# A change to a kernel

A Trainium2 kernel in raw Bass. Each change is traced through the code before it is run; then its result is given, and at the end why.

## The inputs

The reference program's inputs, by name, type and shape:

~~~text
x: float32 [1250, 512]
src: int32 [41250]
dst: int32 [41250]
edge_attr_8: float32 [41250, 8]
L0_gnn_ln_g: float32 [512]
L0_gnn_ln_b: float32 [512]
L0_gnn_Wq: float32 [512, 512]
L0_gnn_bq: float32 [512]
L0_gnn_Wk: float32 [512, 512]
L0_gnn_bk: float32 [512]
L0_gnn_Wv: float32 [512, 512]
L0_gnn_bv: float32 [512]
L0_gnn_W1: float32 [512, 512]
L0_gnn_b1: float32 [512]
L0_gnn_W2: float32 [512, 512]
L0_gnn_b2: float32 [512]
L0_mix_Wq: float32 [512, 512]
L0_mix_bq: float32 [512]
L0_mix_Wk: float32 [512, 512]
L0_mix_bk: float32 [512]
L0_mix_Wv: float32 [512, 512]
L0_mix_bv: float32 [512]
L0_mix_Wp: float32 [512, 512]
L0_mix_bp: float32 [512]
~~~

## The kernel

This version passes the check below. Parts that the changes do not touch are left out, as marked.

~~~python
import concourse.bass as bass
from concourse import mybir
from contextlib import ExitStack
F32 = mybir.dt.float32
BF16 = mybir.dt.bfloat16
I32 = mybir.dt.int32
U32 = mybir.dt.uint32
ALU = mybir.AluOpType
ACT = mybir.ActivationFunctionType
AX = mybir.AxisListType
N, D, H = 1250, 512, 8
HD = D // H
E = 41250
P = 128
NT = 10
NP = NT * P
LAST = N - (NT - 1) * P
# ... lines 18 to 20 left out
SCALE = HD ** -0.5
# ... lines 22 to 27 left out
HALO = 65
WIN = HALO + CJ
RING = 11
X = 110
COLS = N + X
CELLS = NP * COLS
FAR = 4.0e6
EMPTY = 1.2345678
BIG = 2.0 ** 126
FLOOR = -9.0e37
SLOTS = 16
AHEAD = tuple(57 * k + 85 for k in range(NCH))
EDGE = tuple(min(a, N) for a in AHEAD[:-1]) + (COLS,)
PARTS = tuple(-(-(b - a) // 57) for a, b in zip((0,) + EDGE, EDGE))
GROUPS = ((0, 512), (512, 512), (1024, COLS - 1024))
READY = (10, 19, 22)
NW = 3 * NT
NU = NW * 4
# ... lines 46 to 51 stand in the diff
    return PIECES[j][1] * P
def blocks(g):
    d0, n = GROUPS[g]
    return ((0, P, 8), (P, LAST, 9), (N - d0, X, None)) if g == 2 else tuple((i * P, P, d0 // P + i) for i in range(4))
def emptied(k):
    return 16 * sum(PARTS[k % 4:k + 1:4])
class Count:
    def __init__(self, eng, sem):
        self.eng, self.sem, self.n = eng, sem, 0
    def inc(self, instruction):
        instruction.then_inc(self.sem, 1)
        self.n += 1
    def link(self, instruction):
        self.inc(instruction)
        self.eng.wait_ge(self.sem, self.n)
TAU = []
for _j, (_t0, _n) in enumerate(PIECES):
    TAU += [("x", _j, k) for k in range(KC)]
# ... lines 70 to 84 left out
def gps_layer(nc, x, src, dst, w_edge, ln_g, ln_b, Wq, bq, Wk, bk, Wv, bv, W1, b1, W2, b2,
              mWq, mbq, mWk, mbk, mWv, mbv, mWp, mbp, out):
    ctx = ExitStack()
    with ctx:
        ctx.enter_context(nc.allow_non_contiguous_dma(reason="columns of biases; rows of edges"))
        def sb(name, shape, dt=F32):
            return ctx.enter_context(nc.sbuf_tensor(name, shape, dt))
        def sem(name):
            return ctx.enter_context(nc.semaphore(name))
# ... lines 94 to 96 left out
        kv_rows = dram("kv_rows", [N, 2 * D])
        q_rows = dram("q_rows", [NP, D])
        state = dram("state", [NP, SW])
        XRES = sb("XRES", [P, NT, D])
        KT = sb("KT", [P, KC, N])
# ... lines 102 to 114 left out
        iota = sb("iota", [P, P])
# ... lines 116 to 122 left out
        eps_c = sb("eps_c", [P, 1])
        MV = sb("MV", [P, NT, 2])
        stat = sb("stat", [P, 6])
        sq = sb("sq", [P, 2, NT])
        r1 = sb("r1", [P, NT])
        r2 = sb("r2", [P, NT])
        v2 = sb("v2", [P, NT])
        shift = sb("shift", [P, NT])
        gain = sb("gain", [P, NT])
        viol = sb("viol", [QL, 12])
        flag = sb("flag", [1, 1], I32)
        top = sb("top", [QL, 2, SLOTS])
        e_idx = sb("e_idx", [QL, SLOTS], U32)
        w_idx = sb("w_idx", [QL, SLOTS], U32)
        wx = sb("wx", [QL, SLOTS, H])
        xd = sb("xd", [X, NT], U32)
        MX = [sb(f"MX{g}", [P, NT, H]) for g in range(3)]
        DG = [sb(f"DG{g}", [P, NT, H]) for g in range(3)]
        den = sb("den", [P, NT, H])
        nmx = sb("nmx", [P, 4, 2])
# ... lines 143 to 155 stand in the diff
        slot = [ar(2048 * i, 2048).rearrange("p (k n) -> p k n", k=KC) for i in range(4)]
        xnT = ar(8192, 5120).rearrange("p (k n) -> p k n", k=KC)
        x2T = [ar(13312 + 2048 * i, 2048).rearrange("p (k n) -> p k n", k=KC) for i in range(2)]
        ta = ar(17408, 2048).rearrange("p (t d) -> p t d", t=4)
        stg = [ar(19520 + 512 * i, 512) for i in range(2)]
        KM = [ar(13312 + 512 * i, 512) for i in range(2)]
        VM = [ar(14336 + 520 * i, 520).rearrange("p (h c) -> p h c", h=H) for i in range(2)]
        zK = ar(19520, 512)
        eK = ar(20032, 512)
        eQ = [ar(17408 + 1024 * i, 512) for i in range(2)]
        rQ = [ar(17920 + 1024 * i, 512) for i in range(2)]
        valT = ar(8192, 2048).rearrange("p (k n) -> p k n", k=KC)
        W1T = ar(10240, 2048).rearrange("p (k n) -> p k n", k=KC)
        rec = [ar(13312 + 512 * i, 512) for i in range(2)]
        sWq, sWk, sWv, sMq = slot
        sMk, sMv, sMp, sW1 = slot[0], slot[1], slot[2], slot[3]
        sW2, W12 = slot[0], slot[1]
        kvBD = ar(12288, 512).rearrange("p (k n) -> p k n", k=KC)
        ksBD = ar(12800, 512).rearrange("p (k n) -> p k n", k=KC)
        iota_i = ar(20544, 330).bitcast(I32)
# ... lines 176 to 186 left out
        cell = QMN[0:QL, 4660:4990].rearrange("p (k j) -> p k j", k=NCH)
        oneslot = QMN[0:QL, 0:SLOTS * X].rearrange("p (s x) -> p s x", s=SLOTS)
        oc1 = QMN[0:QL, 4000:4160].rearrange("p (c s) -> p c s", c=NT)
        cum = QMN[0:QL, 4160:4320].rearrange("p (c s) -> p c s", c=NT)
        slm = QMN[0:QL, 4320:4480].rearrange("p (c s) -> p c s", c=NT)
        dmx = QMN[0:QL, 4480:4640].rearrange("p (c s) -> p c s", c=NT)
        tot = QMN[0:QL, 3040:3050]
        adj = QMN[0:QL, 3056:3066]
        sW = V[0:QL, 0:4, :].rearrange("p t d -> p (t d)")[:, 0:NCH * WIN].bitcast(I32).rearrange("p (k w) -> p k w", w=WIN)
        dW = V[0:QL, 4:8, :].rearrange("p t d -> p (t d)")[:, 0:NCH * WIN].bitcast(I32).rearrange("p (k w) -> p k w", w=WIN)
        dwin = KT[0:QL, 0:2, :].rearrange("p k n -> p (k n)")[:, 0:NCH * WIN].rearrange("p (k w) -> p k w", w=WIN)
        dtmp = KT[0:QL, 2:4, :].rearrange("p k n -> p (k n)")[:, 0:330].rearrange("p (k j) -> p k j", k=NCH)
        wchk = QT[0:QL, :, :].rearrange("p k n -> p (k n)")[:, 0:330 * H].rearrange("p (t h) -> p t h", h=H)
        PT = [[ar(1024 * i + 512 * hh, 512) for hh in range(2)] for i in range(2)]
        Wt = [ar(15392, 4096).rearrange("p (d h) -> p d h", h=H), ar(4096, 4096).rearrange("p (d h) -> p d h", h=H)]
        ws = [[ar(8192 + 1024 * i + 512 * hh, 512) for hh in range(2)] for i in range(2)]
        KVx = [ar(10240 + 1024 * i, 1024) for i in range(3)]
# ... lines 204 to 212 stand in the diff
        g_q = ar(11492, 512)
        g_kv = ar(12004, 1024, QL)
        g_st = ar(13028, SW)
        g_r = ar(13556, D + H, QL)
        g_b = ar(14076, H * QL, QL).rearrange("p (h e) -> p h e", h=H)
        g_pen = ar(15076, QL, QL)
        g_eq = ar(15201, QL, QL)
        g_of, g_last = ar(15326, 1, QL), ar(15327, 1, QL)
        g_sc, g_ws, g_tm, g_mn = (ar(15328 + 8 * i, H, QL) for i in range(4))
        g_df, g_ex = (ar(15360 + 16 * i, 16, QL) for i in range(2))
        g_prod = ar(19520, 512)
        g_new = ar(20032, SW, QL)
        g_o, g_d, g_wi = (ar(20560 + i, 1, QL).bitcast(U32) for i in range(3))
        g_rec = ar(20563, H)
        g_init = ar(20571, SW)
        bank = [ctx.enter_context(nc.psum_tensor(f"bank{i}", [P, 512], F32)) for i in range(8)]
        s_const = sem("consts_ready")
# ... lines 230 to 264 left out
        s_xn = sem("normed")
# ... lines 266 to 288 left out
        s_nm = sem("shift_ready")
        s_exp = sem("exp_ready")
        s_t = sem("probs_transposed")
        s_ea = sem("even_probs_ready")
        s_ed = sem("odd_probs_ready")
        s_pv = sem("values_summed")
        s_vfa = sem("first_values_kept")
        s_vfd = sem("values_merged")
        s_df = sem("shift_change_ready")
        s_fo = sem("shift_factor_ready")
        s_r = sem("inverse_ready")
        s_fp = sem("factor_spread")
        s_fd = sem("factor_taken")
        s_rp = sem("inverse_spread")
        s_tb = sem("valuesT_ready")
        s_y = sem("y_ready")
        s_yd = sem("y_taken")
# ... lines 306 to 312 stand in the diff
        s_g1 = sem("general_edges_taken")
        s_gg = sem("general_rows_gathered")
        s_gp = sem("general_products_ready")
        s_g2 = sem("general_weighted")
        s_g3 = sem("general_shifted")
        s_ga = sem("general_exp_ready")
        s_g4 = sem("general_weights_ready")
        s_g5 = sem("general_state_ready")
        s_gw = sem("general_state_stored")
        s_gf = sem("general_state_loaded")
        s_g6 = sem("general_values_ready")
        s_g7 = sem("general_added")
        s_gd = sem("general_dve_chain")
        s_kxp = sem("loser_k_transposed")
        s_kxe = sem("loser_k_ready")
        block = ctx.enter_context(nc.Block())
        wv = lambda a: a.rearrange("(k p) n -> p k n", p=P)
# ... lines 330 to 341 left out
        def _(sp):
            tabz = w_tab.rearrange("(p r c) h -> p r (c h)", p=P, r=NT)
            wq = w_edge.rearrange("(k q j) h -> k q j h", k=NCH, q=QL)
            def load_edges():
                for a, to in ((src, sW), (dst, dW)):
                    sp.dma_start(to[:, 1:NCH, :], view(a, CE - HALO, ((CJ, QL), (CE, NCH - 1), (1, WIN)))).then_inc(s_edges, 16)
                    sp.dma_start(to[5:QL, 0, :], view(a, 5 * CJ - HALO, ((CJ, QL - 5), (1, WIN)))).then_inc(s_edges, 16)
                sp.wait_ge(s_pad, 1)
                for a, to in ((src, sW), (dst, dW)):
                    for q in range(5):
                        sp.dma_start(to[q:q + 1, 0, HALO - CJ * q:WIN], view(a, 0, ((1, 1), (1, CJ * (q + 1))))).then_inc(s_edges, 16)
            def empty(k):
                if k == 0:
                    sp.wait_ge(s_zt, 1)
                if k >= 4:
                    sp.wait_ge(s_empty[k % 4], emptied(k - 4))
# ... lines 358 to 360 left out
                for i in range(parts):
                    b, m = a * H + n // parts * i, n // parts
                    sp.dma_start(tabz[:, :, b:b + m], ztile[:, 0:m].unsqueeze(1).to_broadcast([P, NT, m])).then_inc(s_empty[k % 4], 16)
            def load_weights_of_edges(k):
                if k >= RING:
                    scattered(sp, k - RING + 1)
                sp.dma_start(pay[:, k % RING, :, :], wq[k]).then_inc(s_pay[k % 4], 16)
# ... lines 368 to 370 left out
            sp.dma_start(sWq, wv(Wq)).then_inc(s_w4[0], 16)
            load_weights_of_edges(1)
            empty(1)
            sp.dma_start(wchk, w_edge.rearrange("(p t) h -> p t h", p=QL)).then_inc(s_chk, 16)
            sp.dma_start(sWk, wv(Wk)).then_inc(s_w4[1], 16)
# ... lines 376 to 378 left out
            sp.dma_start(sWv, wv(Wv)).then_inc(s_w4[2], 16)
            empty(3)
            sp.dma_start(sMq, wv(mWq)).then_inc(s_w4[3], 16)
            for k in range(4, NCH):
                sp.wait_ge(s_pay[k % 4], 16 * (k // 4))
                load_weights_of_edges(k)
                empty(k)
            tabw = w_tab.rearrange("(t p c) h -> t p (c h)", p=P, c=COLS)
            def load_tile(w):
                g, c = w // NT, w % NT
                d0, n = GROUPS[g]
                if c == 0:
                    scattered(sp, READY[g])
                    if g == 2:
                        sp.wait_ge(s_xs, 16 * SLOTS)
                if w == 0:
                    sp.wait_ge(s_kv, NT)
                    sp.wait_ge(s_qm, 3 * KC)
                if w == 1:
                    sp.wait_ge(s_pr, len(PROJ))
# ... lines 399 to 420 stand in the diff
            pool.memset(ident[:, :], 0.0).then_inc(s_const, 1)
            pool.memset(tri[:, :], 1.0).then_inc(s_const, 1)
            pool.memset(ones[:, :], 1.0).then_inc(s_const, 1)
            pool.memset(eps_c[:, :], EPS).then_inc(s_const, 1)
            pool.iota(iota_i[:, :], [[1250, 330]], base=1, channel_multiplier=0).then_inc(s_const, 1)
            pool.wait_ge(s_const, 5)
            pool.affine_select(out=ident[:, :], in_=ident[:, :], compare_op=ALU.not_equal, fill=1.0,
                               base=0, pattern=[[-1, P]], channel_multiplier=1).then_inc(s_const, 1)
            pool.affine_select(out=tri[:, :], in_=tri[:, :], compare_op=ALU.is_gt, fill=0.0,
                               base=0, pattern=[[1, QL]], channel_multiplier=-1).then_inc(s_const, 1)
            pool.tensor_copy(steps1250[:, :], iota_i[:, :]).then_inc(s_const, 1)
            pool.wait_ge(s_const, 8)
            pool.iota(iota_i[:, 0:P], [[1, P]], base=0, channel_multiplier=0).then_inc(s_const, 1)
            pool.iota(iota_i[:, P:P + NCH], [[57, NCH]], base=85, channel_multiplier=0).then_inc(s_const, 1)
            pool.iota(iota_i[:, 200:201], [[1, 1]], base=0, channel_multiplier=CJ).then_inc(s_const, 1)
            pool.wait_ge(s_const, 11)
            pool.tensor_copy(iota[:, :], iota_i[:, 0:P]).then_inc(s_const, 1)
# ... lines 438 to 459 left out
            def general():
                pool.wait_ge(s_g0, 1)
                pool.dma_start(state.rearrange("(t p) c -> p t c", p=P), g_init.unsqueeze(1).to_broadcast([P, NT, SW])).then_inc(s_gw, 16)
# ... lines 463 to 476 left out
                with pool.Fori(0, GT) as i:
                    pc.n = i * 2 + 1
                    wait_apart(s_g1, i + 1)
                    pool.indirect_dma_start(out=g_q[0:QL, :], out_offset=None, in_=q_rows,
                                            in_offset=bass.IndirectOffsetOnAxis(ap=g_o, axis=0),
                                            bounds_check=N - 1, oob_is_err=False).then_inc(s_gg, 16)
                    pool.indirect_dma_start(out=g_kv, out_offset=None, in_=kv_rows,
                                            in_offset=bass.IndirectOffsetOnAxis(ap=g_d, axis=0),
                                            bounds_check=N - 1, oob_is_err=False).then_inc(s_gg, 16)
                    pool.indirect_dma_start(out=g_st[0:QL, :], out_offset=None, in_=state,
                                            in_offset=bass.IndirectOffsetOnAxis(ap=g_o, axis=0),
                                            bounds_check=N - 1, oob_is_err=False).then_inc(s_gg, 16)
# ... lines 489 to 509 left out
            for c in range(NT):
                if c >= 3:
                    pool.wait_ge(s_pv, 4 * (2 * NT + c - 2))
                pool.indirect_dma_start(out=KVx[c % 3][0:X, :], out_offset=None, in_=kv_rows,
                                        in_offset=bass.IndirectOffsetOnAxis(ap=xd[:, c:c + 1], axis=0),
                                        bounds_check=N - 1, oob_is_err=False).then_inc(s_kvx[c % 3], 16)
        @block.scalar
        def _(act):
            ch = Count(act, s_a)
            act.wait_ge(s_xpad, 1)
            for j, (t0, n) in enumerate(PIECES):
                full = n if j < 2 else n - 1
                act.dma_start(XRES[:, t0:t0 + full, :], x[t0 * P:(t0 + full) * P, :].rearrange("(t p) d -> p t d", p=P)).then_inc(s_x[j], 16)
                if j == 2:
                    act.dma_start(XRES[0:LAST, NT - 1, :], x[(NT - 1) * P:N, :]).then_inc(s_x[j], 16)
# ... lines 525 to 529 left out
            def roots(j):
                t0, n = PIECES[j]
                act.wait_ge(s_mvr, t0 + n)
                act.activation(sq[:, 0, t0:t0 + n], MV[:, t0:t0 + n, 1], ACT.Sqrt, bias=eps_c[:, :]).then_inc(s_sq1, 1)
                act.wait_ge(s_v2, j + 1)
                act.activation(sq[:, 1, t0:t0 + n], v2[:, t0:t0 + n], ACT.Sqrt, bias=eps_c[:, :]).then_inc(s_sq2, 1)
            def residual(j):
                t0, n = PIECES[j]
                for t in range(t0, t0 + n):
                    act.wait_ge(s_xn, t + 1)
                    act.activation(XRES[:, t, :], XRES[:, t, :], ACT.Identity, bias=shift[:, t:t + 1], scale=gain[:, t:t + 1]).then_inc(s_res, 1)
# ... lines 541 to 550 left out
            def take_q(j):
                t0, n = PIECES[j]
                for m in range(KC):
# ... lines 554 to 557 left out
                    act.activation(QT[:, m, t0 * P:(t0 + n) * P], bank[2 + r % 4][:, 0:n * P], ACT.Identity,
                                   bias=qbias[:, m:m + 1], scale=SCALE).then_inc(s_pf[r % 4], 1)
            def k_rows(t):
                tau = TAU_OF["k", t]
                r = rows_of(t)
# ... lines 563 to 593 left out
            def mix_q(j):
                t0, n = PIECES[j]
                for m in range(KC):
# ... lines 597 to 601 left out
                    act.activation(eQ[i % 2][:, 0:n * P], bank[2 + r % 4][:, 0:n * P], ACT.Relu, bias=mqneg[:, m:m + 1], scale=-1.0).then_inc(s_mqn, 1)
                    act.activation(rQ[i % 2][:, 0:n * P], bank[2 + r % 4][:, 0:n * P], ACT.Relu, bias=cols[:, 4, m:m + 1]).then_inc(s_pf[r % 4], 1)
                    act.wait_ge(s_mqn, i + 1)
                    act.activation(eQ[i % 2][:, 0:n * P], eQ[i % 2][:, 0:n * P], ACT.Exp, scale=-1.0).then_inc(s_mqe, 1)
# ... lines 606 to 636 left out
            def exps(u):
# ... lines 638 to 640 left out
                act.wait_ge(s_nm, u + 1)
                for hh in range(2):
                    act.activation(ws[u % 2][hh][:, 0:n], ws[u % 2][hh][:, 0:n], ACT.Exp, bias=nmx[:, u % 4, hh:hh + 1],
                                   accum_out=DG[g][:, c, 2 * p + hh:2 * p + hh + 1]).then_inc(s_exp, 1)
            def even_probs(u):
                g = u // 4 // NT
                nb = len(blocks(g))
                act.wait_ge(s_t, 2 * u + 1)
                if u >= 2:
                    act.wait_ge(s_pv, u - 1)
                act.activation(PT[u % 2][0][:, 0:nb * P], bank[2][:, 0:nb * P], ACT.Copy).then_inc(s_ea, 1)
            def keep(w):
                act.wait_ge(s_pv, 4 * w + 4)
                act.activation(num[:, w, :], bank[4 + w % 2][:, :], ACT.Copy).then_inc(s_vfa, 1)
            def change(w):
                act.wait_ge(s_df, w - NT + 1)
                act.activation(fo[:, w % 2, :], df[:, w % 2, :], ACT.Exp).then_inc(s_fo, 1)
# ... lines 658 to 666 stand in the diff
                    even_probs(u - 1)
                if u < NU:
                    exps(u)
                if p == 0 and NT < w <= NW:
                    change(w - 1)
                if p == 2 and 1 <= w <= NT:
# ... lines 673 to 680 stand in the diff
            def spread(j):
                t0, n = PIECES[j]
                pe.wait_ge(s_r2, j + 1)
                if j:
                    pe.wait_ge(s_r2b, j)
                for i in range(n):
                    last = mm(bank[6][:, i * P:(i + 1) * P], r2[:, t0 + i:t0 + i + 1].to_broadcast([P, P]), ident[:, :], start=True, stop=True)
                last.then_inc(s_r2p, 1)
            def take(tau):
                if tau >= 2:
                    pe.wait_ge(s_ta, tau - 1)
            def transpose_x(j):
                t0, n = PIECES[j]
                pe.wait_ge(s_xn, t0 + n)
                for k in range(KC):
                    tau = TAU_OF["x", j, k]
                    take(tau)
# ... lines 698 to 705 left out
            def fold(i):
# ... lines 707 to 716 left out
                else:
                    for k in range(KC):
                        last = mm(bank[7][:, :], cols[:, 1, k:k + 1].to_broadcast([P, P]), w[:, k, :], start=(k == 0), stop=(k == KC - 1))
# ... lines 720 to 732 left out
            def k_rows(t):
                tau = TAU_OF["k", t]
                r = rows_of(t)
# ... lines 736 to 758 left out
            def losers():
# ... lines 760 to 763 left out
                for s in range(SLOTS):
                    last = mm(bank[7][0:X, 32:32 + NT], oneslot[:, s, :], dmx[:, :, s], start=(s == 0), stop=(s == SLOTS - 1))
# ... lines 766 to 771 left out
            def kv_sum(t):
                r = rows_of(t)
# ... lines 774 to 810 left out
            for k in range(KC):
                last = mm(b[:, :], cols[:, 5, k:k + 1].to_broadcast([P, P]), sW2[:, k, :], start=(k == 0), stop=(k == KC - 1))
# ... lines 813 to 827 left out
            def general():
# ... lines 829 to 835 left out
                with pe.Fori(0, GT) as i:
                    pe.wait_ge(s_g1, i + 1)
                    mm(bank[0][0:QL, 0:QL], g_of.to_broadcast([QL, QL]), ident[0:QL, 0:QL], start=True, stop=True).then_inc(s_gp, 1)
                    pe.wait_ge(s_g2, i + 1)
                    for h in range(H):
                        last = mm(bank[1 + h // 4][0:QL, (h % 4) * QL:(h % 4 + 1) * QL], g_ws[:, h:h + 1].to_broadcast([QL, QL]), ident[0:QL, 0:QL], start=True, stop=True)
# ... lines 842 to 862 left out
            def scores(u):
# ... lines 864 to 874 left out
                m = min(n, N - d0)
# ... lines 876 to 909 left out
            def spread_heads(f, done):
                for p in range(KC):
                    for hh in range(2):
                        last = mm(bank[7][64 * hh:64 * hh + 64, p * P:(p + 1) * P], f[:, 2 * p + hh:2 * p + hh + 1].to_broadcast([P, HD]), ident[:, :],
                                  start=True, stop=True)
                last.then_inc(done, 1)
            def factor(w):
                if 2 * NT - 2 <= w < NW - 2:
                    pe.wait_ge(s_kxe, w - 2 * NT + 3)
                elif w >= NW - 2:
                    pe.wait_ge(s_yd, w - 2 * NT)
# ... lines 921 to 933 left out
            def loser_k(c):
                pe.wait_ge(s_kvx[c % 3], 16 * (c // 3 + 1))
                pe.wait_ge(s_fd, min(NT - 2 + c, NT))
                if c >= 3:
                    pe.wait_ge(s_yd, c - 2)
                for k in range(KC):
                    last = nc.tensor.transpose(bank[7][:, k * X:(k + 1) * X], KVx[c % 3][0:X, k * P:(k + 1) * P], ident[0:X, 0:X])
                last.then_inc(s_kxp, 1)
            for u in range(NU + 6):
# ... lines 943 to 949 left out
                if p == 1 and NT < w <= NW:
                    factor(w - 1)
                if p == 2 and 2 * NT < w <= NW:
                    inverse(w - 1)
                if p == 3 and 2 * NT < w <= NW:
                    ffn(w - 1 - 2 * NT)
                if p == 0 and 2 * NT - 1 <= w < NW - 1:
                    loser_k(w + 1 - 2 * NT)
        @block.vector
        def _(dve):
# ... lines 960 to 963 left out
            v.memset(XRES[96:P, NT - 1, :], 0.0).then_inc(s_xpad, 1)
# ... lines 965 to 969 left out
            v.scalar_tensor_tensor(out=key, in0=sW, scalar=float(N), in1=dW, op0=ALU.mult, op1=ALU.add)
            v.tensor_copy(dwin, dW)
            ch.link(v.scalar_tensor_tensor(out=cell, in0=oc[:, :, :], scalar=float(COLS), in1=dc[:, :, :], op0=ALU.mult, op1=ALU.add))
            def detect(k):
                span = view(key, key.offset + k * WIN + 1, (key.ap[0], (1, CJ), (1, HALO - 1)))
                ch.link(v.tensor_tensor(same, span, key[:, k, HALO:WIN].unsqueeze(2).to_broadcast([QL, CJ, HALO - 1]), ALU.is_equal))
                ch.link(v.tensor_reduce(loser[:, k, :], same, AX.X, ALU.max))
                ch.link(v.scalar_tensor_tensor(out=loser[:, k, :], in0=dc[:, k, :], scalar=float(AHEAD[k]), in1=loser[:, k, :], op0=ALU.is_ge, op1=ALU.max))
                v.scalar_tensor_tensor(out=idx[:, k, :], in0=loser[:, k, :], scalar=FAR, in1=cell[:, k, :], op0=ALU.mult, op1=ALU.add).then_inc(s_idx, 1)
            def checks():
                dve.wait_ge(s_const, 14)
                ch.link(v.tensor_tensor(dtmp, dwin[:, :, HALO:WIN], dwin[:, :, HALO - 1:WIN - 1], ALU.is_lt))
                ch.link(v.tensor_reduce(viol[:, 1:2], dtmp, AX.XY, ALU.max))
                ch.link(v.tensor_tensor(dtmp, dwin[:, :, HALO:WIN], dwin[:, :, 0:CJ], ALU.is_equal))
                ch.link(v.tensor_reduce(viol[:, 2:3], dtmp, AX.XY, ALU.max))
                ch.link(v.tensor_tensor(dtmp, dc[:, :, :], limits[0:QL, :].unsqueeze(2).to_broadcast([QL, NCH, CJ]), ALU.is_ge))
                ch.link(v.tensor_reduce(viol[:, 3:4], dtmp, AX.XY, ALU.max))
                for i in range(2):
                    ch.link(v.tensor_reduce(viol[:, 4 + i:5 + i], dc[:, READY[i]:NCH, :], AX.XY, ALU.min))
                    ch.link(v.tensor_scalar(viol[:, 4 + i:5 + i], viol[:, 4 + i:5 + i], float(GROUPS[i + 1][0]), None, ALU.is_lt))
                dve.wait_ge(s_chk, 16)
                ch.link(v.tensor_scalar(zeq[:, :, :].rearrange("p k j -> p (k j)"), wchk[:, :, 0], EMPTY, None, ALU.is_equal))
                ch.link(v.tensor_reduce(viol[:, 6:7], zeq, AX.XY, ALU.max))
            def moments(j):
                t0, n = PIECES[j]
                dve.wait_ge(s_x[j], 32 if j == 2 else 16)
                for t in range(t0, t0 + n):
                    ch.link(v.bn_stats(stat[:, :], XRES[:, t, :]))
                    ch.inc(v.bn_aggr(MV[:, t, :], stat[:, :]))
# ... lines 999 to 1002 left out
                ch.link(v.reciprocal(r1[:, a:b], sq[:, 0, a:b]))
# ... lines 1004 to 1007 left out
            def normed(j):
                t0, n = PIECES[j]
                if j:
                    dve.wait_ge(s_tt, TAU_OF["x", j - 1, KC - 1] + 1)
                for i in range(n):
                    t = t0 + i
                    v.tensor_scalar(ta[:, i, :], XRES[:, t, :], MV[:, t, 0:1], r1[:, t:t + 1], ALU.subtract, ALU.mult).then_inc(s_xn, 1)
                dve.wait_ge(s_sq2, j + 1)
                v.reciprocal(r2[:, t0:t0 + n], sq[:, 1, t0:t0 + n]).then_inc(s_r2, 1)
# ... lines 1017 to 1039 left out
            def take_k(j, m):
                t0, n = PIECES[j]
                a, b = t0 * P, min((t0 + n) * P, N)
# ... lines 1043 to 1053 left out
            normed(0)
# ... lines 1055 to 1057 left out
            normed(1)
# ... lines 1059 to 1073 left out
            normed(2)
# ... lines 1075 to 1087 left out
            def whole(out_, in_, less, per):
                ch.link(v.tensor_scalar(out_, in_, -less, 1.0 / per, ALU.add, ALU.mult))
                ch.link(v.tensor_scalar(out_, out_, RNE, None, ALU.add))
                ch.link(v.tensor_scalar(out_, out_, RNE, None, ALU.subtract))
# ... lines 1092 to 1098 left out
            ch.link(v.tensor_reduce(viol[:, 7:8], flat(loser), AX.X, ALU.add))
            ch.link(v.tensor_scalar(viol[:, 7:8], viol[:, 7:8], float(SLOTS), None, ALU.is_gt))
            ok, rest, pf, dl, ol, tc_, chn, ei, sl, bad = (lists[:, i, :] for i in range(10))
            ch.link(v.tensor_scalar(ok, top[:, 0, :], 0.5, None, ALU.is_gt))
            ch.link(v.tensor_scalar(bad, ok, -1.0, -FAR, ALU.add, ALU.mult))
            ch.link(v.tensor_scalar(rest, top[:, 0, :], -1.0, None, ALU.add))
            whole(pf, rest, (N - 1) / 2, N)
            ch.link(v.scalar_tensor_tensor(out=dl, in0=pf, scalar=-float(N), in1=rest, op0=ALU.mult, op1=ALU.add))
            ch.link(v.tensor_scalar(rest, top[:, 1, :], -1.0, None, ALU.add))
            ch.link(v.scalar_tensor_tensor(out=ol, in0=pf, scalar=-float(N), in1=rest, op0=ALU.mult, op1=ALU.add))
# ... lines 1109 to 1113 left out
            ch.link(v.tensor_tensor(oc1, tc_.unsqueeze(1).to_broadcast([QL, NT, SLOTS]), iota[0:QL, 0:NT].unsqueeze(2).to_broadcast([QL, NT, SLOTS]), ALU.is_equal))
            ch.link(v.tensor_tensor(oc1, oc1, ok.unsqueeze(1).to_broadcast([QL, NT, SLOTS]), ALU.mult))
            ch.link(v.tensor_tensor_scan(flat(cum), flat(oc1), ones[:, 0:1].to_broadcast([QL, NT * SLOTS]), 0.0, ALU.add, ALU.mult))
            v.tensor_reduce(tot, oc1, AX.X, ALU.add).then_inc(s_tot, 1)
            dve.wait_ge(s_tot, 1)
            ch.link(v.tensor_tensor(adj, tot, cum[:, :, SLOTS - 1], ALU.subtract))
            ch.link(v.tensor_tensor(dmx, oc1, dl.unsqueeze(1).to_broadcast([QL, NT, SLOTS]), ALU.mult))
            dve.wait_ge(s_base, 1)
            ch.link(v.tensor_tensor(adj, bank[7][0:QL, 0:NT], adj, ALU.add))
            ch.link(v.tensor_reduce(viol[:, 8:9], bank[7][0:QL, 16:16 + NT], AX.X, ALU.max))
            ch.link(v.tensor_scalar(viol[:, 8:9], viol[:, 8:9], float(X), None, ALU.is_gt))
            ch.link(v.tensor_tensor(slm, cum, adj.unsqueeze(2).to_broadcast([QL, NT, SLOTS]), ALU.add))
            ch.link(v.tensor_tensor(slm, slm, oc1, ALU.mult))
            ch.link(v.tensor_reduce(sl, slm.rearrange("p c s -> p s c"), AX.X, ALU.add))
            ch.link(v.tensor_scalar(sl, sl, -1.0, None, ALU.add))
            ch.link(v.scalar_tensor_tensor(out=rest, in0=ol, scalar=float(COLS), in1=sl, op0=ALU.mult, op1=ALU.add))
            ch.link(v.tensor_scalar(rest, rest, float(N), None, ALU.add))
            v.tensor_tensor(w_idx[:, :], rest, bad, ALU.add).then_inc(s_lists, 1)
            v.tensor_tensor(oneslot, sl.unsqueeze(2).to_broadcast([QL, SLOTS, X]), iota[0:QL, 0:X].unsqueeze(1).to_broadcast([QL, SLOTS, X]), ALU.is_equal).then_inc(s_hot, 1)
            v.tensor_reduce(viol[:, 0:1], viol[:, 1:9], AX.X, ALU.max).then_inc(s_viol, 1)
            dve.wait_ge(s_xdp, 1)
            v.tensor_copy(xd[:, :], bank[7][0:X, 32:32 + NT]).then_inc(s_xd, 1)
# ... lines 1136 to 1169 left out
            for b in range(2):
                got = bank[6 + b][:, 0:4 * HV].rearrange("p (k c) -> p k c", k=2)
                for a in range(2):
                    q = slice(64 * a, 64 * a + 64)
                    v.tensor_copy(kvBD[q, 2 * b:2 * b + 2, 64 * a:64 * a + 64], got[q, :, HV * a:HV * a + HD])
                    last = v.tensor_copy(ksBD[q, 2 * b:2 * b + 2, 64 * a:64 * a + 64], got[q, :, HV * a + HD:HV * a + HV].to_broadcast([64, 2, HD]))
# ... lines 1176 to 1183 left out
            for t in range(NT):
                last = v.tensor_tensor(XRES[:, t, :], XRES[:, t, :], bias_row[0][:, :], ALU.add)
            ch.link(last)
            for j, (t0, n) in enumerate(PIECES):
                if j:
                    dve.wait_ge(s_pr, PROJ_OF["my", t0 - 1] + 1)
                for k in range(KC):
                    ra, rb = PROJ_OF["ma", j, k], PROJ_OF["mb", j, k]
                    dve.wait_ge(s_pr, rb + 1)
                    v.reciprocal(rec[k % 2][:, 0:n * P], bank[2 + rb % 4][:, 0:n * P]).then_inc(s_pf[rb % 4], 1)
                    taken(dve, ("mb", j, k))
                    v.tensor_tensor(valT[:, k, 0:n * P], bank[2 + ra % 4][:, 0:n * P], rec[k % 2][:, 0:n * P], ALU.mult).then_inc(s_pf[ra % 4], 1)
                for t in range(t0, t0 + n):
                    r = PROJ_OF["my", t]
                    dve.wait_ge(s_pr, r + 1)
                    v.tensor_tensor(XRES[:, t, :], bank[2 + r % 4][:, :], XRES[:, t, :], ALU.add).then_inc(s_pf[r % 4], 1)
            def general():
                gc = Count(dve, s_gd)
                heads = lambda a: a.rearrange("p (h d) -> p h d", h=H)
                over = lambda a: a.unsqueeze(2).to_broadcast([QL, H, HD])
# ... lines 1204 to 1213 left out
                with dve.Fori(0, GT) as i:
# ... lines 1215 to 1220 left out
                    gc.link(v.tensor_scalar(g_eq, bank[0][0:QL, 0:QL], g_of, None, ALU.is_equal))
                    v.tensor_scalar(g_pen, g_eq, -1.0, BIG, ALU.add, ALU.mult)
                    gc.link(v.tensor_tensor(g_prod[0:QL, 0:QL], g_eq, tri[:, :], ALU.mult))
                    gc.link(v.tensor_reduce(g_last, g_prod[0:QL, 0:QL], AX.X, ALU.max))
# ... lines 1225 to 1227 left out
                    gc.link(v.tensor_reduce(g_sc, heads(g_prod[0:QL, :]), AX.X, ALU.add))
# ... lines 1229 to 1231 left out
                    for b in range(2):
                        gc.link(v.tensor_tensor(g_b[:, 4 * b:4 * b + 4, :], bank[1 + b][0:QL, 0:4 * QL].rearrange("p (h e) -> p h e", h=4),
                                                g_pen.unsqueeze(1).to_broadcast([QL, 4, QL]), ALU.add))
                    gc.link(v.tensor_reduce(g_tm, g_b, AX.X, ALU.max))
                    gc.link(v.tensor_tensor(g_mn, g_st[0:QL, 0:H], g_tm, ALU.max))
                    v.tensor_tensor(g_df[:, 0:H], g_st[0:QL, 0:H], g_mn, ALU.subtract)
                    v.tensor_tensor(g_df[:, H:2 * H], g_ws, g_mn, ALU.subtract).then_inc(s_g3, 1)
# ... lines 1239 to 1243 left out
                    dve.wait_ge(s_gp, i * 3 + (NT + 3))
                    gc.link(v.tensor_tensor(g_new[:, H:2 * H], bank[4][0:QL, 0:H], g_new[:, H:2 * H], ALU.add))
                    gc.link(v.tensor_tensor(g_new[:, 2 * H:SW], bank[3][0:QL, :], g_new[:, 2 * H:SW], ALU.add))
                    v.tensor_copy(g_new[:, 0:H], g_mn).then_inc(s_g5, 1)
                gc.n = GT * per
                for c in range(NT):
                    dve.wait_ge(s_gf, 16 * c + 16)
                    gc.link(v.tensor_scalar(g_rec, g_st[:, H:2 * H], 1e-16, None, ALU.add))
                    gc.link(v.reciprocal(g_rec, g_rec))
                    if c:
                        dve.wait_ge(s_gp, NT + 3 * GT + 2 * c)
                    v.tensor_tensor(heads(g_prod), heads(g_st[:, 2 * H:SW]), g_rec.unsqueeze(2).to_broadcast([P, H, HD]), ALU.mult).then_inc(s_g6, 1)
                    dve.wait_ge(s_gp, NT + 3 * GT + 2 * c + 2)
                    v.tensor_tensor(XRES[:, c, :], bank[1][:, :], XRES[:, c, :], ALU.add).then_inc(s_g7, 1)
                for k in range(KC):
                    last = v.memset(W12[:, k, :], 0.0)
                gc.link(last)
# ... lines 1261 to 1269 stand in the diff
                if w >= 2:
                    dve.wait_ge(s_s, 8 * (w - 1))
                v.tensor_scalar(pen[w % 2][:, 0:n], Wt[w % 2][:, 0:n, 0], EMPTY, -BIG, ALU.is_equal, ALU.mult).then_inc(s_pen, 1)
            def weighted(u):
                w, p = u // 4, u % 4
                g, c = w // NT, w % NT
                n = GROUPS[g][1]
                if u >= 2:
                    dve.wait_ge(s_t, 2 * u - 2)
                for hh in range(2):
                    h = 2 * p + hh
                    dve.wait_ge(s_s, 2 * u + hh + 1)
                    v.tensor_tensor_reduce(out=ws[u % 2][hh][:, 0:n], in0=bank[SB[(2 * u + hh) % 3]][:, 0:n], in1=Wt[w % 2][:, 0:n, h],
                                           scale=1.0, scalar=MX[g - 1][:, c, h:h + 1] if g else FLOOR, op0=ALU.mult, op1=ALU.max,
                                           accum_out=MX[g][:, c, h:h + 1]).then_inc(s_ttr, 1)
                dve.wait_ge(s_ttr, 2 * u + 2)
                v.tensor_scalar(nmx[:, u % 4, :], MX[g][:, c, 2 * p:2 * p + 2], -1.0, None, ALU.mult).then_inc(s_nm, 1)
# ... lines 1287 to 1292 left out
            def change(w):
# ... lines 1294 to 1296 left out
                v.tensor_tensor(df[:, w % 2, :], MX[g - 1][:, c, :], MX[g][:, c, :], ALU.subtract).then_inc(s_df, 1)
            def merge(w):
# ... lines 1299 to 1303 left out
                ch.link(v.tensor_tensor(den[:, c, :], den[:, c, :], DG[g][:, c, :], ALU.add))
                if g == 2:
                    ch.link(v.tensor_scalar(den[:, c, :], den[:, c, :], 1e-16, None, ALU.add))
                    v.reciprocal(rd[:, w % 2, :], den[:, c, :]).then_inc(s_r, 1)
                to = tm if g == 2 else num[:, c, :]
                dve.wait_ge(s_fp, w - NT + 1)
                if g == 1:
                    dve.wait_ge(s_vfa, c + 1)
                v.tensor_tensor(to, bank[7][:, :], num[:, c, :], ALU.mult).then_inc(s_fd, 1)
                dve.wait_ge(s_fd, w - NT + 1)
                dve.wait_ge(s_pv, 4 * w + 4)
                v.tensor_tensor(to, bank[4 + w % 2][:, :], to, ALU.add).then_inc(s_vfd, 1)
                dve.wait_ge(s_vfd, w - NT + 1)
            def scaled(c):
                dve.wait_ge(s_rp, c + 1)
                if c:
                    dve.wait_ge(s_y, c)
# ... lines 1321 to 1368 stand in the diff
                if u < NU:
                    weighted(u)
                if 1 <= u <= NU:
                    odd_probs(u - 1)
                if p == 0 and NT < w <= NW:
                    change(w - 1)
                if p == 1 and NT < w <= NW:
                    merge(w - 1)
                if p == 2 and 2 * NT < w <= NW:
                    scaled(w - 1 - 2 * NT)
                if p == 2 and w < NW - 1:
# ... lines 1380 to 1387 stand in the diff
_OUTS = [((N, D), 'float32')]
def kernel(**inputs):
    import numpy as _np
    import concourse.bacc as _bacc
    from concourse import mybir as _mybir
    from concourse.bass_utils import run_bass_kernel_spmd as _run
    nc = _bacc.Bacc("TRN2", target_bir_lowering=False, num_devices=1)
    arrays, args = {}, []
    for name in _INS:
        a = _np.ascontiguousarray(inputs[name])
        arrays[f"in_{name}_dram"] = a
        args.append(nc.dram_tensor(f"in_{name}_dram", a.shape, _mybir.dt.from_np(a.dtype), kind="ExternalInput").ap())
    for i, (shape, dtype) in enumerate(_OUTS):
        dt = _mybir.dt.from_np(_np.dtype(dtype))
        args.append(nc.dram_tensor(f"out_{i}_dram", shape, dt, kind="ExternalOutput").ap())
    gps_layer(nc, *args)
    r = _run(nc, [arrays], core_ids=[0])
    got = tuple(r.results[0][f"out_{i}_dram"] for i in range(len(_OUTS)))
    return got[0]
~~~

## The check

Each version is built for the chip and then run in the instruction-level simulator with its race detector on. The run must end, and the outputs must be finite and agree with the reference within bounds. A version can fail by a data race, a semaphore race, a deadlock, NaN or inf, wrong values, a read of memory that it has not written, or a refusal by the build. The simulator fills memory that was never written with NaN and refuses most reads of bytes that still belong to an earlier tile.

## Change 1, to the kernel above

~~~diff
--- before.py
+++ after.py
@@ -46,6 +46,7 @@
 GT = E // QL
 SW = D + 2 * H
 SB = (0, 1, 6)
+FIN = ((0, 8), (8, 2))
 def rows_of(t):
     return LAST if t == NT - 1 else P
 def cols_of(j):
@@ -143,13 +144,10 @@
         fo = sb("fo", [P, 2, H])
         df = sb("df", [P, 2, H])
         rd = sb("rd", [P, 2, H])
-        hot = sb("hot", [P, 48])
-        down16 = sb("down16", [P, 48])
-        dig = sb("dig", [P, 16])
-        di = sb("di", [P, 8], I32)
-        lmv = sb("lmv", [P, 2])
+        down16 = sb("down16", [P, 16])
         lstat = sb("lstat", [P, 6])
-        lr = sb("lr", [P, 2])
+        lmv = sb("lmv", [P, NT, 2])
+        lr = sb("lr", [P, 4, NT])
         idle = sb("idle", [1, 2])
         def ar(a, n, parts=P):
             return AR[0:parts, a:a + n]
@@ -204,9 +202,11 @@
         KTx = [ar(13312 + 440 * i, 440).rearrange("p (k n) -> p k n", k=KC) for i in range(2)]
         pen = [ar(14192 + 256 * i, 256).bitcast(BF16) for i in range(2)]
         tb = ar(14704, 512)
-        xt = ar(19520, 512)
         tm = ar(20032, 512)
-        yo = [ar(20544, 512), ar(21056, 512)]
+        y51 = ar(20544, 408).rearrange("p (t c) -> p t c", t=8)
+        hot = ar(20960, 384).rearrange("p (t c) -> p t c", t=8)
+        dig = ar(21344, 96).rearrange("p (t c) -> p t c", t=8)
+        di = ar(21440, 96).bitcast(I32).rearrange("p (t c) -> p t c", t=8)
         g_src = ar(8192, GT, QL).bitcast(I32)
         g_dst = ar(8522, GT, QL).bitcast(I32)
         g_w = ar(8852, GT * H, QL)
@@ -306,7 +306,9 @@
         s_var = sem("var_ready")
         s_sqr = sem("root_ready")
         s_fin = sem("final_ready")
-        s_out = [sem(f"out_stored{i}") for i in range(2)]
+        s_out = sem("out_stored")
+        s_lg = sem("final_gain_ready")
+        s_o = sem("final_normed")
         s_g0 = sem("general_rows_ready")
         s_gl = sem("general_edges_loaded")
         s_gq = sem("general_q_stored")
@@ -399,22 +401,22 @@
                 if w >= 2:
                     sp.wait_ge(s_ttr, 8 * (w - 1))
                 sp.dma_start(Wt[w % 2][:, 0:n, :].rearrange("p d h -> p (d h)"), tabw[c, :, d0 * H:(d0 + n) * H]).then_inc(s_wl[w % 2], 16)
-            def store(c):
-                sp.wait_ge(s_fin, c + 1)
-                r = rows_of(c)
-                sp.dma_start(out[c * P:c * P + r, :], yo[c % 2][0:r, :]).then_inc(s_out[c % 2], 16)
+            def store(b):
+                sp.wait_ge(s_fin, b + 1)
+                c0, n = FIN[b]
+                if b:
+                    sp.dma_start(out[(NT - 1) * P:N, :], XRES[0:LAST, NT - 1, :]).then_inc(s_out, 16)
+                    n -= 1
+                sp.dma_start(out[c0 * P:(c0 + n) * P, :].rearrange("(t p) d -> p t d", p=P), XRES[:, c0:c0 + n, :]).then_inc(s_out, 16)
             sp.wait_ge(s_flag, 1)
             with sp.If(sp.value_load(flag[0:1, 0:1], min_val=0, max_val=P) > 0):
                 scattered(sp, NCH - 1)
                 sp.wait_ge(s_xs, 16 * SLOTS)
             for w in range(NW):
                 load_tile(w)
-                if w >= 23:
-                    store(w - 23)
-            for c in range(7, NT):
-                store(c)
-            for i in range(2):
-                sp.wait_ge(s_out[i], 16 * NT // 2)
+            for b in range(2):
+                store(b)
+            sp.wait_ge(s_out, 48)
         @block.gpsimd
         def _(pool):
             pool.memset(ztile[:, :], EMPTY).then_inc(s_zt, 1)
@@ -658,9 +660,14 @@
             def loser_k(c):
                 act.wait_ge(s_kxp, c + 1)
                 act.activation(KTx[c % 2][:, :, :].rearrange("p k n -> p (k n)"), bank[7][:, 0:KC * X], ACT.Copy).then_inc(s_kxe, 1)
-            def root(c):
-                act.wait_ge(s_var, c + 1)
-                act.activation(lr[:, 0:1], lmv[:, 1:2], ACT.Sqrt, bias=eps_c[:, :]).then_inc(s_sqr, 1)
+            def root(b):
+                c0, n = FIN[b]
+                act.wait_ge(s_var, c0 + n)
+                act.activation(lr[:, 0, c0:c0 + n], lmv[:, c0:c0 + n, 1], ACT.Sqrt, bias=eps_c[:, :]).then_inc(s_sqr, 1)
+            def normed(b):
+                act.wait_ge(s_lg, b + 1)
+                for c in range(FIN[b][0], FIN[b][0] + FIN[b][1]):
+                    act.activation(XRES[:, c, :], XRES[:, c, :], ACT.Identity, bias=lr[:, 3, c:c + 1], scale=lr[:, 2, c:c + 1]).then_inc(s_o, 1)
             for u in range(NU + 8):
                 w, p = u // 4, u % 4
                 if 1 <= u <= NU:
@@ -673,8 +680,10 @@
                     keep(w - 1)
                 if p == 0 and 2 * NT - 1 <= w < NW - 1:
                     loser_k(w + 1 - 2 * NT)
-                if p == 0 and w >= 2 * NT + 2:
-                    root(w - 2 - 2 * NT)
+                if p == 0 and w in (NW - 1, NW + 1):
+                    root(w // NW)
+                if p == 2 and w == NW - 1 or p == 0 and w == NW + 1:
+                    normed(w // NW)
         @block.tensor
         def _(pe):
             mm = nc.tensor.matmul
@@ -1261,9 +1270,7 @@
             dve.wait_ge(s_flag, 1)
             with dve.If(dve.value_load(flag[0:1, 0:1], min_val=0, max_val=P) > 0):
                 general()
-            ch.link(v.tensor_scalar(down16[:, 0:16], iota[:, 0:16], 16.0, -1.0, ALU.subtract, ALU.mult))
-            ch.link(v.tensor_copy(down16[:, 16:32], down16[:, 0:16]))
-            ch.link(v.tensor_copy(down16[:, 32:48], down16[:, 0:16]))
+            ch.link(v.tensor_scalar(down16[:, :], iota[:, 0:16], 16.0, -1.0, ALU.subtract, ALU.mult))
             def mask(w):
                 n = GROUPS[w // NT][1]
                 dve.wait_ge(s_wl[w % 2], 16 * (w // 2 + 1))
@@ -1321,48 +1328,55 @@
                 v.tensor_tensor(tb, bank[7][:, :], tm, ALU.mult).then_inc(s_tb, 1)
             def added(c):
                 dve.wait_ge(s_y, c + 1)
-                v.tensor_tensor(xt, bank[7][:, :], XRES[:, c, :], ALU.add).then_inc(s_yd, 1)
+                v.tensor_tensor(XRES[:, c, :], bank[7][:, :], XRES[:, c, :], ALU.add).then_inc(s_yd, 1)
                 dve.wait_ge(s_yd, c + 1)
-                ch.link(v.bn_stats(lstat[:, :], xt))
-                v.bn_aggr(lmv[:, :], lstat[:, :]).then_inc(s_var, 1)
-                dve.wait_ge(s_var, c + 1)
-            def final(c):
-                dve.wait_ge(s_sqr, c + 1)
-                ch.link(v.reciprocal(lr[:, 1:2], lr[:, 0:1]))
-                if c >= 2:
-                    dve.wait_ge(s_out[c % 2], 16 * (c // 2))
-                y = yo[c % 2]
-                ch.link(v.tensor_scalar(y, xt, lmv[:, 0:1], lr[:, 1:2], ALU.subtract, ALU.mult))
-                ch.link(v.tensor_scalar(hot[:, :], y[:, 64:112], 0.5, None, ALU.is_gt))
-                ch.link(v.tensor_tensor(hot[:, :], hot[:, :], down16[:, :], ALU.mult))
-                ch.link(v.tensor_reduce(dig[:, 0:3], hot[:, :].rearrange("p (a b) -> p a b", b=16), AX.X, ALU.max))
-                ch.link(v.tensor_scalar(dig[:, 3:6], dig[:, 0:3], 0.0, None, ALU.is_gt))
-                ch.link(v.tensor_scalar(dig[:, 0:3], dig[:, 0:3], 16.0, -1.0, ALU.subtract, ALU.mult))
-                ch.link(v.tensor_tensor(dig[:, 0:3], dig[:, 0:3], dig[:, 3:6], ALU.mult))
-                ch.link(v.scalar_tensor_tensor(out=dig[:, 6:7], in0=dig[:, 1:2], scalar=16.0, in1=dig[:, 0:1], op0=ALU.mult, op1=ALU.add))
-                ch.link(v.tensor_copy(di[:, 0:1], dig[:, 6:7]))
-                ch.link(v.tensor_copy(di[:, 1:2], dig[:, 2:3]))
-                ch.link(v.tensor_tensor(di[:, 2:3], di[:, 0:1], di[:, 1:2], ALU.logical_shift_left))
-                ch.link(v.tensor_scalar(di[:, 2:3], di[:, 2:3], 255, None, ALU.bitwise_and))
-                ch.link(v.tensor_tensor(di[:, 3:4], di[:, 0:1], di[:, 1:2], ALU.logical_shift_right))
-                ch.link(v.tensor_copy(dig[:, 7:9], di[:, 2:4]))
-                ch.link(v.tensor_scalar(dig[:, 9:11], y[:, 39:41], 0.5, None, ALU.is_gt))
-                ch.link(v.tensor_scalar(dig[:, 11:12], y[:, 0:1], 0.5, None, ALU.is_gt))
-                ch.link(v.tensor_tensor(dig[:, 9:11], dig[:, 9:11], dig[:, 11:12].to_broadcast([P, 2]), ALU.mult))
-                ch.link(v.tensor_tensor(dig[:, 12:13], dig[:, 9:10], dig[:, 10:11], ALU.mult))
-                ch.link(v.tensor_tensor(dig[:, 10:11], dig[:, 10:11], dig[:, 12:13], ALU.subtract))
-                ch.link(v.tensor_tensor(dig[:, 12:14], dig[:, 7:9], dig[:, 9:11], ALU.mult))
-                ch.link(v.tensor_tensor(dig[:, 14:15], dig[:, 12:13], dig[:, 13:14], ALU.add))
-                ch.link(v.tensor_copy(di[:, 4:5], dig[:, 14:15]))
-                ch.link(v.tensor_scalar(di[:, 5:6], di[:, 4:5], 15, None, ALU.bitwise_and))
-                ch.link(v.tensor_scalar(di[:, 6:7], di[:, 4:5], 4, None, ALU.logical_shift_right))
-                ch.link(v.tensor_copy(dig[:, 12:14], di[:, 5:7]))
-                ch.link(v.tensor_tensor(dig[:, 15:16], dig[:, 9:10], dig[:, 10:11], ALU.add))
-                ch.link(v.tensor_scalar(dig[:, 15:16], dig[:, 15:16], 2.0, None, ALU.mult))
-                for a in range(2):
-                    ch.link(v.tensor_scalar(hot[:, 16 * a:16 * a + 16], iota[:, 0:16], dig[:, 12 + a:13 + a], dig[:, 15:16], ALU.is_equal, ALU.mult))
-                ch.link(v.tensor_tensor(y[:, 128:160], y[:, 128:160], hot[:, 0:32], ALU.add))
-                v.tensor_tensor(y, y, xt, ALU.add).then_inc(s_fin, 1)
+                ch.link(v.bn_stats(lstat[:, :], XRES[:, c, :]))
+                v.bn_aggr(lmv[:, c, :], lstat[:, :]).then_inc(s_var, 1)
+            def digits(b):
+                c0, n = FIN[b]
+                t = slice(c0, c0 + n)
+                dve.wait_ge(s_sqr, b + 1)
+                y, ht, dg, dn = y51[:, 0:n, :], hot[:, 0:n, :], dig[:, 0:n, :], di[:, 0:n, :]
+                mean = lambda m: lmv[:, t, 0:1].to_broadcast([P, n, m])
+                v.tensor_tensor(y[:, :, 0:48], XRES[:, t, 64:112], mean(48), ALU.subtract)
+                v.tensor_tensor(y[:, :, 48:49], XRES[:, t, 0:1], mean(1), ALU.subtract)
+                v.tensor_tensor(y[:, :, 49:51], XRES[:, t, 39:41], mean(2), ALU.subtract)
+                ch.link(v.reciprocal(lr[:, 1, t], lr[:, 0, t]))
+                v.tensor_scalar(lr[:, 2, t], lr[:, 1, t], 1.0, None, ALU.add)
+                v.scalar_tensor_tensor(out=lr[:, 3, t], in0=lmv[:, t, 0], scalar=-1.0, in1=lr[:, 1, t], op0=ALU.mult, op1=ALU.mult).then_inc(s_lg, 1)
+                ch.link(v.tensor_tensor(y, y, lr[:, 1, t].unsqueeze(2).to_broadcast([P, n, 51]), ALU.mult))
+                v.tensor_scalar(dg[:, :, 3:6], y[:, :, 48:51], 0.5, None, ALU.is_gt)
+                ch.link(v.tensor_scalar(ht, y[:, :, 0:48], 0.5, None, ALU.is_gt))
+                v.tensor_tensor(dg[:, :, 6:8], dg[:, :, 4:6], dg[:, :, 3:4].to_broadcast([P, n, 2]), ALU.mult)
+                four = lambda a: a.rearrange("p t (a b) -> p t a b", b=16)
+                ch.link(v.tensor_tensor(four(ht), four(ht), down16[:, :].unsqueeze(1).unsqueeze(1).to_broadcast([P, n, 3, 16]), ALU.mult))
+                v.tensor_tensor(dg[:, :, 8:9], dg[:, :, 6:7], dg[:, :, 7:8], ALU.mult)
+                ch.link(v.tensor_reduce(dg[:, :, 0:3], four(ht), AX.X, ALU.max))
+                v.tensor_tensor(dg[:, :, 7:8], dg[:, :, 7:8], dg[:, :, 8:9], ALU.subtract)
+                ch.link(v.tensor_scalar(dn[:, :, 0:3], dg[:, :, 0:3], 16.0, -1.0, ALU.subtract, ALU.mult))
+                v.tensor_tensor(dg[:, :, 8:9], dg[:, :, 6:7], dg[:, :, 7:8], ALU.add)
+                ch.link(v.tensor_scalar(dn[:, :, 0:3], dn[:, :, 0:3], 15, None, ALU.bitwise_and))
+                v.tensor_scalar(dg[:, :, 8:9], dg[:, :, 8:9], 2.0, None, ALU.mult)
+                ch.link(v.tensor_scalar(dn[:, :, 1:2], dn[:, :, 1:2], 4, None, ALU.logical_shift_left))
+                ch.link(v.tensor_tensor(dn[:, :, 3:4], dn[:, :, 0:1], dn[:, :, 1:2], ALU.bitwise_or))
+                ch.link(v.tensor_tensor(dn[:, :, 4:5], dn[:, :, 3:4], dn[:, :, 2:3], ALU.logical_shift_left))
+                v.tensor_tensor(dn[:, :, 5:6], dn[:, :, 3:4], dn[:, :, 2:3], ALU.logical_shift_right)
+                ch.link(v.tensor_scalar(dn[:, :, 4:5], dn[:, :, 4:5], 255, None, ALU.bitwise_and))
+                ch.link(v.tensor_copy(dg[:, :, 9:11], dn[:, :, 4:6]))
+                ch.link(v.tensor_tensor(dg[:, :, 9:11], dg[:, :, 9:11], dg[:, :, 6:8], ALU.mult))
+                ch.link(v.tensor_tensor(dn[:, :, 6:7], dg[:, :, 9:10], dg[:, :, 10:11], ALU.add))
+                v.tensor_scalar(dn[:, :, 7:8], dn[:, :, 6:7], 15, None, ALU.bitwise_and)
+                ch.link(v.tensor_scalar(dn[:, :, 8:9], dn[:, :, 6:7], 4, None, ALU.logical_shift_right))
+                ch.link(v.tensor_copy(dg[:, :, 9:11], dn[:, :, 7:9]))
+                hb = ht[:, :, 0:32].rearrange("p t (a b) -> p t a b", b=16)
+                ch.link(v.tensor_tensor(hb, iota[:, 0:16].unsqueeze(1).unsqueeze(1).to_broadcast([P, n, 2, 16]),
+                                        dg[:, :, 9:11].unsqueeze(3).to_broadcast([P, n, 2, 16]), ALU.is_equal))
+                ch.link(v.tensor_tensor(ht[:, :, 0:32], ht[:, :, 0:32], dg[:, :, 8:9].to_broadcast([P, n, 32]), ALU.mult))
+            def finish(b):
+                c0, n = FIN[b]
+                t = slice(c0, c0 + n)
+                dve.wait_ge(s_o, c0 + n)
+                v.tensor_tensor(XRES[:, t, 128:160], XRES[:, t, 128:160], hot[:, 0:n, 0:32], ALU.add).then_inc(s_fin, 1)
             mask(0)
             for u in range(NU + 8):
                 w, p = u // 4, u % 4
@@ -1380,8 +1394,10 @@
                     mask(w + 1)
                 if p == 3 and 2 * NT < w <= NW:
                     added(w - 1 - 2 * NT)
-                if p == 0 and w >= 2 * NT + 2:
-                    final(w - 2 - 2 * NT)
+                if p == 1 and w in (NW - 1, NW + 1):
+                    digits(w // NW)
+                if p == 3 and w in (NW - 1, NW + 1):
+                    finish(w // NW)
 _INS = ['x', 'src', 'dst', 'edge_attr_8', 'L0_gnn_ln_g', 'L0_gnn_ln_b', 'L0_gnn_Wq', 'L0_gnn_bq', 'L0_gnn_Wk', 'L0_gnn_bk',
         'L0_gnn_Wv', 'L0_gnn_bv', 'L0_gnn_W1', 'L0_gnn_b1', 'L0_gnn_W2', 'L0_gnn_b2', 'L0_mix_Wq', 'L0_mix_bq',
         'L0_mix_Wk', 'L0_mix_bk', 'L0_mix_Wv', 'L0_mix_bv', 'L0_mix_Wp', 'L0_mix_bp']
~~~

### Trace

1. Hunks in order.
 - Constants: `FIN = ((0, 8), (8, 2))`.
 - SBUF: `hot`, `dig` and `di` leave their own tensors; `down16` shrinks to 16; `lmv` becomes [P,NT,2] and `lr` [P,4,NT].
 - AR: `xt` and `yo` go; `y51`, `hot`, `dig`, `di` sit at 20544 to 21536.
 - Semaphores: `s_out` is now one; `s_lg` and `s_o` are new.
 - SP: two `store` calls, three DMAs, wait 48.
 - ACT: `root(b)`, `normed(b)`.
 - DVE: a short `down16`; `added` works in place in XRES; `final` becomes `digits` and `finish`; the schedule lines change.

2. AR space. `y51` is 8 x 51 = 408, so 20544 to 20952. `hot` is 8 x 48 = 384, 20960 to 21344. `dig` and `di` take 96 each, ending at 21536. The old `yo[1]` ended at 21056 + 512 = 21568, so the arena holds this, and `tm` ends at 20544. Does another tenant still use these words? `g_init` and `iota_i` overlap them, as they overlapped `yo`. DVE wrote `yo` from u = 88; it now writes `y51` first at u = 117, and no DMA reads these words any more. The named SBUF tensors shrink: 122 words per partition go (16+8+48+48 and 2) or change into 16+20+40, a net loss.

3. Trip counts. NW = 30, NU = 120, u runs 0 to 127. `added(c)` runs at p = 3, w = c + 21: c = 7 at u = 115, c = 8 at 119, c = 9 at 123. `root(0)` is at u = 116, `digits(0)` at 117, `normed(0)` at 118, `finish(0)` at 119. `29 // 30` is 0 and `31 // 30` is 1. `root(1)` and `normed(1)` are at 124, `digits(1)` at 125, `finish(1)` at 127, the last trip. All calls occur.

4. Is there a wait cycle? `root(0)` waits `s_var` 8, given by `added(7)` in DVE trip 115, the same one-trip lag the old `root` had. `digits(0)` waits `s_sqr` 1. Ahead of it in DVE trip 117 is `merge(28)`, which needs `s_pv` 116; that needs the even probabilities of u = 115, which ACT issues in trip 116 before `root`. `normed(0)` waits `s_lg` 1 from DVE trip 117, and ACT's `exps(118)` before it needs only `weighted(118)`, which follows `digits(0)`. `finish(0)` waits `s_o` 8 from ACT trip 118; neither side needs a later trip. In batch 1 ACT runs `root(1)` before `normed(1)`, so `s_sqr` reaches 2 before ACT blocks on `s_lg` 2. The chain is acyclic on the printed lines.

5. XRES in place. `added` writes `XRES[:, c, :]` and increments `s_yd`; DVE waits `s_yd` c + 1 before `bn_stats`. Could ACT overwrite tiles 0 to 7 while `digits(0)` still reads columns 64:112, 0 and 39:41? Those three subtractions precede the linked `reciprocal`, and `s_lg` is raised by a later DVE instruction; the Trainium skill describes ScalarE, VectorE and GpSimdE queues as strict FIFO, and the semaphore wait after `reciprocal` stands between those reads and the increment. `normed` waits `s_lg`, so the reads are over. `finish` waits `s_o` c0 + n before touching 128:160. Meanwhile `added(8)` writes tile 8 only.

6. The removed `dve.wait_ge(s_var, c + 1)`. Who needed it? `lmv[:, c, :]` is next read by ACT after `s_var` 8 or 10, and by DVE after `s_sqr`, which ACT raises after that wait; the read follows the aggregate through ACT. `lstat` is rewritten by the next tile's `bn_stats` a full four trips later, with many linked DVE waits and `s_yd` between.

7. Same-engine reads after writes inside `digits`, since a VectorE DRAIN does not make such a read safe by itself, as the Trainium skill warns. The unlinked writes are each followed by a linked instruction before their reader: `dg[3:6]` then linked `ht`, then `dg[6:8]`; then linked `four(ht)`, then `dg[8]`; then linked reduce, then `dg[7]`; then linked `dn`, then `dg[8]`; then linked mask, then the doubling. `dn[5]` is followed by the linked `& 255` before the copy. `dn[7]` is followed by linked `dn[8]`. `lr[2]` and `lr[3]` both read linked `lr[1]`. `y` is written by three subtractions, and the linked reciprocal stands before the multiply. No adjacent unlinked pair depends on each other.

8. Values. `down16` is 16 - i, so the maximum is 16 minus the first hot index, or 0 for none. `(d - 16) * -1` gives the index, or 16 for none, and `& 15` makes that 0, replacing the old comparison. Shift by 4 and `bitwise_or` equals 16*hi + lo. Shifts, 255 mask, the two selectors (6 plain, 7 minus the product) and the factor 2 match the old columns 9, 10 and 15. The old result was (x - m)r + x + hot; ACT computes x(1 + r) - mr, with `lr[2]` = r + 1 and `lr[3]` = -mr, and `finish` adds hot to 128:160. Equal up to rounding.

9. Operand rules. `four(ht)` and `hb` have partition plus three free dimensions; the skill gives `tensor_tensor` three 3-D patterns, and partitions are carried separately as a channel count. `[P,n,2,16]` thus fits. Integer ops have integer operands on both sides; fp32-to-int32 output appears on `dn[0:3]` and `dn[6]`, with small exact values. All operands are in SBUF. ACT bias and scale are [P,1] columns, as in `residual`.

10. Unwritten memory? `y51`, `hot[0:48]`, `dig` 0 to 10 and `di` 0 to 8 are each written before being read. Rows 98 to 127 of tile 9 begin from the memset of `XRES[96:P]`.

11. Stores. `store(0)` waits `s_fin` 1 and writes rows 0 to 1023. `store(1)` waits 2, writes 98 rows from 1152, then n = 1 and rows 1024 to 1151. Total 1250 rows, three increments of 16, one wait for the full 48, so no partial count is ever waited on. `finish` is ordered after ACT, so the DMA sees both writers.

12. Weighing. Lines of `ffn` are not printed; nothing printed shows another reader of `xt` or XRES there. The riskiest new access is ACT's in-place write of XRES in `normed`, closed by `act.wait_ge(s_lg, b + 1)` on one side and `dve.wait_ge(s_o, c0 + n)` on the other. The forecast is a pass; the remaining doubt is the three-free-dimension broadcasts at build time.

Verdict before the run: it passes the check (chance of passing: 86 in 100).

### Result

The version passed the check.

## Why change 1 passed

A near version deadlocked:

~~~text
DeadlockException: Deadlock detected!
simulate(): machine quiescent with 38 timeline(s) still parked — deadlock:
  core 0 I-10016: parked on SemWait { wait: SyncWait { sync_type: semaphore, id: 207, ant_name: Some("final_normed"), wait_mode: sem_ge_imm, wait_value: Some(8), wait_reg: None }, receive_overhead_ns: 7 }
  core 0 I-10141: parked on SemWait { wait: SyncWait { sync_type: semaphore, id: 96, ant_name: Some("barrier_Pool_Activation_PE_DVE_SP_gather"), wait_mode: sem_ge_imm, wait_value: Some(4), wait_reg: None }, receive_overhead_ns: 8 }
[cut]
~~~

From that version to this one:

~~~diff
--- before.py
+++ after.py
@@ -1373,6 +1373,9 @@
                                         dg[:, :, 9:11].unsqueeze(3).to_broadcast([P, n, 2, 16]), ALU.is_equal))
                 ch.link(v.tensor_tensor(ht[:, :, 0:32], ht[:, :, 0:32], dg[:, :, 8:9].to_broadcast([P, n, 32]), ALU.mult))
+            def finish(b):
+                c0, n = FIN[b]
+                t = slice(c0, c0 + n)
                 dve.wait_ge(s_o, c0 + n)
-                v.tensor_tensor(XRES[:, t, 128:160], XRES[:, t, 128:160], ht[:, :, 0:32], ALU.add).then_inc(s_fin, 1)
+                v.tensor_tensor(XRES[:, t, 128:160], XRES[:, t, 128:160], hot[:, 0:n, 0:32], ALU.add).then_inc(s_fin, 1)
             mask(0)
             for u in range(NU + 8):
@@ -1394,4 +1397,6 @@
                 if p == 1 and w in (NW - 1, NW + 1):
                     digits(w // NW)
+                if p == 3 and w in (NW - 1, NW + 1):
+                    finish(w // NW)
 _INS = ['x', 'src', 'dst', 'edge_attr_8', 'L0_gnn_ln_g', 'L0_gnn_ln_b', 'L0_gnn_Wq', 'L0_gnn_bq', 'L0_gnn_Wk', 'L0_gnn_bk',
         'L0_gnn_Wv', 'L0_gnn_bv', 'L0_gnn_W1', 'L0_gnn_b1', 'L0_gnn_W2', 'L0_gnn_b2', 'L0_mix_Wq', 'L0_mix_bq',
~~~

The easiest break was a wait cycle between ACT and DVE across trips. `normed(0)` runs in ACT trip u = 118, after `exps(118)`, and that waits `act.wait_ge(s_nm, u + 1)`, that is 119. Only `weighted(118)`, in DVE trip 118, supplies it. DVE must therefore pass trip 117 without needing any result of `normed(0)`.

The version does this: `digits(0)` in trip 117 ends without waiting on `s_o`, and `finish(0)` waits in trip 119, after `weighted(118)` and `weighted(119)`.

The near version put `dve.wait_ge(s_o, c0 + n)` at the end of `digits`. In trip 117 DVE waited for `s_o` 8, ACT waited for `s_nm` 119 before reaching `normed(0)`, and DVE could not issue `weighted(118)`. The message names `final_normed` with wait value 8, exactly c0 + n for batch 0. Batch 1 shows no such cycle in the printed code: `normed(1)` at u = 124 needs only `s_lg` 2, which `digits(1)` raises ahead of the wait. A run of batch 1 alone: not run.

The deciding rule comes from the code: each engine issues its trips in program order, so a wait may not precede the instruction that its producer needs.

On a chip. No chip run of this version is shown, and a pass in the simulator leaves that open.

The trace in hindsight. The forecast was right. Step 4 decided it: `exps(118)` needs `weighted(118)`, "which follows `digits(0)`", and `finish(0)` needs only ACT trip 118.

Step 2, "122 words per partition go": the old tensors are 48 + 48 + 16 + 8 + 2 + 2 = 124; `lr` was missed. The new 76 still shrink it.

Step 2, "no DMA reads these words any more": true of the output stores, but `general()` has a DMA from `g_init`, at 20571 to 21099.

Step 4, "needs only `weighted(118)`": lines of `exps` are left out and `even_probs(117)` also precedes `normed(0)`, waiting on `s_t` 235 and `s_pv` 116.

Step 9, "All operands are in SBUF": true of `digits` and `finish`, but the changed line of `added` still reads `bank[7]`, which is PSUM; it is that instruction's only PSUM input.

The pass settles the doubt over three-free-dimension broadcasts for this build.

To carry over. When a per-tile tail is batched and split between two engines inside a software-pipelined loop, check for each new wait that everything its producer's engine issues first can be met by instructions ahead of that wait. Here that placed the wait two trips after `digits(0)`.
